# A change to a kernel

A Trainium2 kernel in Tile for eight cores. Each change is traced through the code before it is run; then its result is given, and at the end why.

## The inputs

From the reference program:

~~~python
kernel_name = 'mk_perceiver_d1_seqx_r2_31ae89'
~~~

The reference program's inputs, by name, type and shape, before any split over the cores:

~~~text
x: bfloat16 [16, 128, 512]
ctx_1024: bfloat16 [16, 2048, 512]
L0_attn_Wq_down: bfloat16 [512, 1024]
L0_attn_Wk_down: bfloat16 [512, 1024]
L0_attn_Wv_down: bfloat16 [512, 1024]
L0_attn_Wq_up_c: bfloat16 [64, 16]
L0_attn_Wq_up_e: bfloat16 [64, 16]
L0_attn_Wk_up_c: bfloat16 [64, 16]
L0_attn_Wk_up_e: bfloat16 [64, 16]
L0_attn_Wv_up: bfloat16 [64, 32]
L0_attn_Wc: bfloat16 [512, 512]
L0_ffn_Wr: bfloat16 [8, 512]
L0_ffn_A: bfloat16 [8, 64, 512]
L0_ffn_Bw: bfloat16 [8, 512, 64]
~~~

## The kernel

This version passes the check below.

~~~python
import math
import numpy as np
from concourse import mybir
A8 = ("core_a", "core_b", "hbm")
A4 = ("core_a", "core_b")
BF = mybir.dt.bfloat16
F16 = mybir.dt.float16
F32 = mybir.dt.float32
AF = mybir.ActivationFunctionType
OP = mybir.AluOpType
X = mybir.AxisListType.X
ALL = [list(range(8))]
def input_shard_spec():
    return {
        "x": (A8, None, None),
        "ctx_1024": (A8, None, None),
        "L0_attn_Wq_down": (None, A8),
        "L0_attn_Wk_down": (None, A8),
        "L0_attn_Wv_down": (None, A8),
        "L0_ffn_A": (A4, None, "hbm"),
        "L0_ffn_Bw": (A4, "hbm", None),
    }
def _rope_tables():
    inv = 1.0 / 10000.0 ** (np.arange(0, 16, 2, dtype=np.float32) / 16)
    f = np.arange(128, dtype=np.float32)[:, None] * inv[None, :]
    emb = np.concatenate([f, f], -1)
    c, s = np.cos(emb), np.sin(emb)
    s[:, 0::2] *= -1.0
    return np.concatenate([c, s], -1).astype(np.float32)
def kernel(tc, ins, outs):
    nc = tc.nc
    out = outs[0]
    V, S, G, T = nc.vector, nc.scalar, nc.gpsimd, nc.tensor
    scale = 1.0 / math.sqrt(32.0)
    with (
        tc.sbuf_pool(name="const", bufs=1) as cp,
        tc.sbuf_pool(name="work", bufs=2) as wp,
        tc.sbuf_pool(name="stat", bufs=4) as st,
        tc.psum_pool(name="tcp", bufs=2) as tcp,
        tc.psum_pool(name="tpp", bufs=2) as tpp,
        tc.psum_pool(name="mpp", bufs=3) as mpp,
        tc.psum_pool(name="opp", bufs=1) as opp,
    ):
        S.preload_act_table_set("natural_log_exp_and_others")
        xs = cp.tile([128, 2, 512], BF, name="xs")
        nc.sync.dma_start(out=xs[:], in_=ins["x"].rearrange("b t d -> t b d"))
        cx = [[cp.tile([128, 4, 512], BF, name=f"cx{b}{c}") for c in range(4)] for b in range(2)]
        def load_ctx(b, c):
            nc.sync.dma_start(
                out=cx[b][c][:],
                in_=ins["ctx_1024"][b, 512 * c:512 * c + 512, :].rearrange("(p a) d -> p a d", p=128),
            )
        load_ctx(0, 0)
        load_ctx(0, 1)
        wd = cp.tile([128, 3, 4, 128], BF, name="wd")
        for i, n in enumerate("qkv"):
            nc.sync.dma_start(out=wd[:, i], in_=ins[f"L0_attn_W{n}_down"].rearrange("(j p) h -> p j h", p=128))
        load_ctx(0, 2)
        load_ctx(0, 3)
        fa = cp.tile([128, 256], BF, name="fa")
        nc.sync.dma_start(out=fa[:], in_=ins["L0_ffn_A"].rearrange("e r h -> (e r) h"))
        fb = cp.tile([128, 2, 2, 64], BF, name="fb")
        for e in range(2):
            nc.sync.dma_start(out=fb[:, :, e, :], in_=ins["L0_ffn_Bw"][e].rearrange("(k p) r -> p k r", p=128))
        for c in range(4):
            load_ctx(1, c)
        wc = cp.tile([128, 4, 512], BF, name="wc")
        nc.sync.dma_start(out=wc[:], in_=ins["L0_attn_Wc"].rearrange("(j p) d -> p j d", p=128))
        ib = cp.tile([128, 128], BF, name="ib")
        V.memset(ib[:], 0.0)
        G.affine_select(out=ib[:], in_=ib[:], compare_op=OP.not_equal, fill=1.0, base=0,
                        pattern=[[-1, 128]], channel_multiplier=1)
        up = cp.tile([128, 3, 32], BF, name="up")
        G.dma_start(out=up[0:64, 0, 0:16], in_=ins["L0_attn_Wq_up_c"][:, :])
        G.dma_start(out=up[0:64, 0, 16:32], in_=ins["L0_attn_Wq_up_e"][:, :])
        G.dma_start(out=up[0:64, 1, 0:16], in_=ins["L0_attn_Wk_up_c"][:, :])
        G.dma_start(out=up[0:64, 1, 16:32], in_=ins["L0_attn_Wk_up_e"][:, :])
        G.dma_start(out=up[0:64, 2, :], in_=ins["L0_attn_Wv_up"][:, :])
        upb = cp.tile([128, 3, 64], BF, name="upb")
        G.memset(upb[:], 0.0)
        ih = cp.tile([128, 128], F16, name="ih")
        V.tensor_copy(ih[:], ib[:])
        eps = cp.tile([128, 1], F32, name="eps")
        V.memset(eps[:], 1e-5)
        rope = cp.tile([128, 32], F32, name="rope")
        G.dma_start(out=rope[:], in_=nc.inline_tensor(_rope_tables(), name="rope_tab")[:, :])
        wr = cp.tile([8, 512], BF, name="wr")
        G.dma_start(out=wr[:], in_=ins["L0_ffn_Wr"][:, :])
        G.dma_start(out=up[64:128], in_=up[0:64])
        mask = cp.tile([128, 4, 128], BF, name="mask")
        G.memset(mask[:], 0.0)
        G.affine_select(out=mask[:], in_=mask[:], compare_op=OP.is_ge, fill=-1e30, base=0,
                        pattern=[[0, 4], [-1, 128]], channel_multiplier=1)
        vaug = [cp.tile([128, 16, 33], F16, name=f"vaug{b}") for b in range(2)]
        for b in range(2):
            G.memset(vaug[b][:, :, 32:33], 1.0)
        for hp in range(2):
            G.tensor_copy(upb[64 * hp:64 * hp + 64, :, 32 * hp:32 * hp + 32], up[64 * hp:64 * hp + 64])
        def layernorm(dst, src):
            s6 = st.tile([128, 6], F32, name="s6")
            V.bn_stats(out=s6[:], in_=src)
            mv = st.tile([128, 2], F32, name="mv")
            V.bn_aggr(out=mv[:], in_=s6[:])
            ls = st.tile([128, 1], F32, name="ls")
            S.activation(ls[:], mv[:, 1:2], AF.Ln, bias=eps[:], scale=1.0)
            rs = st.tile([128, 1], F32, name="rs")
            S.activation(rs[:], ls[:], AF.Exp, scale=-0.5)
            V.tensor_scalar(out=dst, in0=src, scalar1=mv[:, 0:1], scalar2=rs[:], op0=OP.subtract, op1=OP.mult)
        def transpose4(dst, src, ident, dt, eng):
            tp = tpp.tile([128, 512], dt, name="tp")
            for j in range(4):
                T.transpose(tp[:, 128 * j:128 * j + 128], src(j), ident[:])
            if eng is S:
                S.copy(dst, tp[:])
            else:
                eng.tensor_copy(dst, tp[:])
        xnT = []
        for b in range(2):
            xn = wp.tile([128, 512], F16, name="xn")
            layernorm(xn[:], xs[:, b])
            t = cp.tile([128, 512], F16, name=f"xnT{b}")
            transpose4(t[:], lambda j: xn[:, 128 * j:128 * j + 128], ih, F16, V)
            xnT.append(t)
        wsend = cp.tile([128, 1280], F16, name="wsend")
        wall = cp.tile([128, 8, 1280], F16, name="wall")
        def prep_weights():
            wdT = cp.tile([128, 3, 512], BF, name="wdT")
            for i in range(3):
                transpose4(wdT[:, i], lambda j: wd[:, i, j, :], ib, BF, S)
            for i in range(3):
                mm = mpp.tile([128, 512], F32, name="mm")
                for j in range(4):
                    T.matmul(mm[:, 64 * j:64 * j + 64], wdT[:, i, 128 * j:128 * j + 128], upb[:, i, :],
                             start=True, stop=True)
                V.tensor_copy(wsend[:, 256 * i:256 * i + 256], mm[:, 0:256])
            tp = tpp.tile([128, 512], BF, name="tp")
            for k in range(2):
                T.transpose(tp[:, 128 * k:128 * k + 128], fa[:, 128 * k:128 * k + 128], ib[:])
            for k in range(2):
                T.transpose(tp[:, 256 + 128 * k:384 + 128 * k], fb[:, k].rearrange("p e r -> p (e r)"), ib[:])
            V.tensor_copy(wsend[:, 768:1280], tp[:])
            with tc.collective(replica_groups=ALL, shared_outs=[wall[:]], sems=1) as cc:
                (recv,) = cc.sems
                inc = cc.remote_dma_broadcast_einops(wall[:], wsend[:], remote_sem=recv, repeat="R p f -> S p R f")
                cc.wait_inc(recv, inc, acquire=[wall[:]])
        wrT = cp.tile([128, 4, 8], BF, name="wrT")
        def prep_router():
            tp = tpp.tile([128, 512], BF, name="tp")
            for j in range(4):
                T.transpose(tp[:, 8 * j:8 * j + 8], wr[:, 128 * j:128 * j + 128], ib[0:8, 0:8])
            V.tensor_copy(wrT[:].rearrange("p a b -> p (a b)"), tp[:, 0:32])
        state = [dict() for _ in range(2)]
        def xattn_chunk(b, c):
            s = state[b]
            cxt = cx[b][c]
            cT = wp.tile([128, 4, 512], BF, name="cT")
            for hf in range(2):
                tp = tcp.tile([128, 1024], BF, name="tc")
                for k in range(8):
                    j, a = 2 * hf + k // 4, k % 4
                    T.transpose(tp[:, 128 * k:128 * k + 128], cxt[:, a, 128 * j:128 * j + 128], ib[:])
                dst = cT[:, 2 * hf:2 * hf + 2, :].rearrange("p a b -> p (a b)")
                if hf == 0:
                    V.tensor_copy(dst, tp[:])
                else:
                    S.copy(dst, tp[:])
            sp = mpp.tile([128, 512], F32, name="mm")
            for j in range(4):
                T.matmul(sp[:], xnT[b][:, 128 * j:128 * j + 128], cT[:, j, :], start=(j == 0), stop=(j == 3))
            nm = st.tile([128, 1], F32, name="nm")
            V.tensor_reduce(out=nm[:], in_=sp[:], axis=X, op=OP.max, negate=True)
            if c > 0:
                nm2 = st.tile([128, 1], F32, name="nm2")
                V.tensor_tensor(out=nm2[:], in0=nm[:], in1=s["nm"][:], op=OP.min)
                nm = nm2
                al = st.tile([128, 1], F32, name="al")
                S.activation(al[:], s["nm"][:], AF.Exp, bias=nm[:], scale=-1.0)
            s["nm"] = nm
            P = wp.tile([128, 512], F16, name="P")
            z = st.tile([128, 1], F32, name="z")
            S.activation(P[:], sp[:], AF.Exp, bias=nm[:], scale=1.0, accum_out=z[:])
            if c > 0:
                z2 = st.tile([128, 1], F32, name="z2")
                V.scalar_tensor_tensor(out=z2[:], in0=s["z"][:], scalar=al[:], in1=z[:], op0=OP.mult, op1=OP.add)
                z = z2
            s["z"] = z
            pT = wp.tile([128, 512], F16, name="pT")
            transpose4(pT[:], lambda a: P[:, 128 * a:128 * a + 128], ih, F16, V)
            o = opp.tile([128, 512], F32, name="o")
            for a in range(4):
                T.matmul(o[:], pT[:, 128 * a:128 * a + 128], cxt[:, a, :], start=(a == 0), stop=(a == 3))
            acc = wp.tile([128, 512], F32, name=f"acc{b}")
            if c == 0:
                S.copy(acc[:], o[:])
            else:
                V.scalar_tensor_tensor(out=acc[:], in0=s["acc"][:], scalar=al[:], in1=o[:], op0=OP.mult, op1=OP.add)
            s["acc"] = acc
            if c == 3:
                rz = st.tile([128, 1], F32, name="rz")
                V.reciprocal(rz[:], z[:])
                x1 = wp.tile([128, 512], F32, name="x1")
                V.scalar_tensor_tensor(out=x1[:], in0=acc[:], scalar=rz[:], in1=xs[:, b], op0=OP.mult, op1=OP.add)
                s["x1"] = x1
        def tail(b):
            s = state[b]
            x1 = s["x1"]
            xn = wp.tile([128, 512], F16, name="xn")
            layernorm(xn[:], x1[:])
            x1T = wp.tile([128, 512], F16, name="x1T")
            transpose4(x1T[:], lambda j: xn[:, 128 * j:128 * j + 128], ih, F16, V)
            qkT = []
            for i in range(3):
                mm = mpp.tile([128, 512], F32, name="mm")
                for j in range(4):
                    T.matmul(mm[:], x1T[:, 128 * j:128 * j + 128],
                             wall[:, :, 256 * i + 64 * j:256 * i + 64 * j + 64], start=(j == 0), stop=(j == 3))
                m3 = mm[:].rearrange("p (h d) -> p h d", d=32)
                if i == 2:
                    S.copy(vaug[b][:, :, 0:32], m3)
                    continue
                q = wp.tile([128, 16, 32], F16, name=f"q{i}")
                S.copy(q[:, :, 0:16], m3[:, :, 0:16])
                t1 = wp.tile([128, 16, 16], F16, name="t1")
                t2 = wp.tile([128, 16, 16], F16, name="t2")
                cb = rope[:, 0:16].unsqueeze(1).to_broadcast([128, 16, 16])
                V.tensor_tensor(out=t1[:], in0=m3[:, :, 16:32], in1=cb, op=OP.mult)
                for par in range(2):
                    sb_ = rope[:, 16 + par:32:2].unsqueeze(1).to_broadcast([128, 16, 8])
                    V.tensor_tensor(out=t2[:, :, par::2], in0=m3[:, :, 17 - par:32:2], in1=sb_, op=OP.mult)
                V.tensor_tensor(out=q[:, :, 16:32], in0=t1[:], in1=t2[:], op=OP.add)
                qT = wp.tile([128, 512], F16, name=f"qT{i}")
                transpose4(qT[:], lambda j: q[:, 4 * j:4 * j + 4, :].rearrange("p h d -> p (h d)"), ih, F16,
                           V if i else S)
                qkT.append(qT)
            qT, kT = qkT
            yn = wp.tile([128, 4, 4, 32], F16, name="yn")
            for gp in range(2):
                yp = mpp.tile([128, 2, 4, 33], F32, name="mm")
                for gi in range(2):
                    g = 2 * gp + gi
                    mm = mpp.tile([128, 4, 128], F32, name="mm")
                    T.matmul(mm[:].rearrange("p a b -> p (a b)"), ib[:], mask[:].rearrange("p a b -> p (a b)"),
                             start=True, stop=False)
                    r = slice(32 * g, 32 * g + 32)
                    for bb in range(4):
                        T.matmul(mm[:, bb, :], qT[r, 128 * bb:128 * bb + 128], kT[r, 128 * bb:128 * bb + 128],
                                 start=False, stop=(bb == 3), tile_position=(32 * g, 0))
                    mx = st.tile([128, 4], F32, name="mx")
                    V.tensor_reduce(out=mx[:], in_=mm[:], axis=X, op=OP.max)
                    nmx = st.tile([128, 4], F32, name="nmx")
                    V.tensor_scalar(out=nmx[:], in0=mx[:], scalar1=-scale, scalar2=None, op0=OP.mult)
                    p = wp.tile([128, 4, 128], F16, name="p")
                    for bb in range(4):
                        S.activation(p[:, bb, :], mm[:, bb, :], AF.Exp, bias=nmx[:, bb:bb + 1], scale=scale)
                    pT = wp.tile([128, 512], F16, name="pT2")
                    transpose4(pT[:], lambda a: p[:, a, :], ih, F16, V)
                    for bb in range(4):
                        T.matmul(yp[:, gi, bb, :], pT[:, 128 * bb:128 * bb + 128], vaug[b][:, 4 * bb + g, :],
                                 start=True, stop=True)
                rz = st.tile([128, 2, 4, 1], F32, name="rzy")
                V.reciprocal(rz[:], yp[:, :, :, 32:33])
                V.tensor_tensor(out=yn[:, :, 2 * gp:2 * gp + 2, :].rearrange("p b g d -> p g b d"),
                                in0=yp[:, :, :, 0:32], in1=rz[:].to_broadcast([128, 2, 4, 32]), op=OP.mult)
            yT = wp.tile([128, 512], F16, name="yT")
            transpose4(yT[:], lambda j: yn[:, j].rearrange("p g d -> p (g d)"), ih, F16, V)
            mm = mpp.tile([128, 512], F32, name="mm")
            for j in range(4):
                T.matmul(mm[:], yT[:, 128 * j:128 * j + 128], wc[:, j, :], start=(j == 0), stop=(j == 3))
            x2 = wp.tile([128, 512], F32, name="x2")
            V.tensor_tensor(out=x2[:], in0=mm[:], in1=x1[:], op=OP.add)
            xn2 = wp.tile([128, 512], F16, name="xn2")
            layernorm(xn2[:], x2[:])
            r2 = wp.tile([128, 512], F32, name="r2")
            G.tensor_tensor(out=r2[:], in0=x2[:], in1=xn2[:], op=OP.add)
            x2T = wp.tile([128, 512], F16, name="x2T")
            transpose4(x2T[:], lambda j: xn2[:, 128 * j:128 * j + 128], ih, F16, V)
            lg = mpp.tile([128, 8], F32, name="mm")
            for j in range(4):
                T.matmul(lg[:], x2T[:, 128 * j:128 * j + 1].to_broadcast([128, 128]), wrT[:, j, :],
                         start=(j == 0), stop=(j == 3))
            m8 = st.tile([128, 8], F32, name="m8")
            V.max(out=m8[:], in_=lg[:])
            ge = st.tile([128, 8], F32, name="ge")
            V.tensor_scalar(out=ge[:], in0=lg[:], scalar1=m8[:, 0:1], scalar2=None, op0=OP.subtract)
            ex = st.tile([128, 8], F32, name="ex")
            S.activation(ex[:], ge[:], AF.Exp)
            gs = st.tile([128, 8], F32, name="gs")
            gz = st.tile([128, 1], F32, name="gz")
            V.scalar_tensor_tensor(out=gs[:], in0=lg[:], scalar=m8[:, 1:2], in1=ex[:], op0=OP.is_ge, op1=OP.mult,
                                   accum_out=gz[:])
            gr = st.tile([128, 1], F32, name="gr")
            V.reciprocal(gr[:], gz[:])
            gc = st.tile([128, 4], F32, name="gc")
            for hp in range(2):
                r = slice(64 * hp, 64 * hp + 64)
                V.tensor_scalar(out=gc[r, :], in0=gs[r, hp::2], scalar1=gr[r, :], scalar2=None, op0=OP.mult)
            mid = mpp.tile([128, 4, 128], F32, name="mm")
            for c in range(4):
                for j in range(4):
                    T.matmul(mid[:, c, :], wall[:, 2 * c + j // 2, 768 + 128 * (j % 2):896 + 128 * (j % 2)],
                             x2T[:, 128 * j:128 * j + 128], start=(j == 0), stop=(j == 3))
            mg = wp.tile([128, 4, 128], F16, name="mg")
            V.tensor_tensor(out=mg[:], in0=mid[:], in1=gc[:].unsqueeze(2).to_broadcast([128, 4, 128]), op=OP.mult)
            fo = mpp.tile([128, 2, 256], F32, name="mm")
            for c in range(4):
                T.matmul(fo[:], mg[:, c, :], wall[:, 2 * c:2 * c + 2, 1024:1280], start=(c == 0), stop=(c == 3))
            res = wp.tile([128, 512], BF, name="res")
            V.tensor_tensor(out=res[:], in0=fo[:].rearrange("p a b -> p (a b)"), in1=r2[:], op=OP.add)
            ob = cp.tile([128, 8, 512], BF, name=f"ob{b}")
            with tc.collective(replica_groups=ALL, shared_outs=[ob[:]], sems=1) as cc:
                (recv,) = cc.sems
                inc = cc.remote_dma_broadcast_einops(ob[:], res[:], remote_sem=recv, repeat="R p f -> S p R f")
                cc.wait_inc(recv, inc, acquire=[ob[:]])
            nc.sync.dma_start(out=out.rearrange("(r b) t d -> b t r d", b=2)[b], in_=ob[:])
        for c in range(4):
            xattn_chunk(0, c)
        prep_weights()
        prep_router()
        for c in range(4):
            xattn_chunk(1, c)
        tail(0)
        tail(1)
~~~

## The check

Each version is built for the chip and then run in the instruction-level simulator with its race detector on. The run must end, and the outputs must be finite and agree with the reference within bounds. A version can fail by a data race, a semaphore race, a deadlock, NaN or inf, wrong values, a read of memory that it has not written, or a refusal by the build. The simulator fills memory that was never written with NaN and refuses most reads of bytes that still belong to an earlier tile. Tile gives a tile its slot at its first write; tiles of one tag take their slots in the order in which the code first writes them, while other ready work may be reordered; a deadlock over slots is found when the kernel is built. The race detector takes semaphore waits and drains, with what follows from them, as order. Queue order serves between TensorE's matmuls and transposes, except in the row-tile case below; on another engine it does not order a compute instruction's write after an earlier compute instruction's read, whatever the distance. It also counts as data races, when nothing orders them, two engines on one PSUM bank and 32-partition quadrant, reads included; two matmuls from different row tiles of one tiling mode into one bank and quadrant; and two Pool instructions in which different Q7 cores both read or both write the same 16 partitions, the cores being counted from each operand's start partition. A wait on an engine's compute instruction covers its earlier compute instructions. Most reads of SBUF or PSUM bytes last written under another tensor's name are refused, padding included.

## Change 1, to the kernel above

~~~diff
--- before.py
+++ after.py
@@ -1,3 +1,4 @@
+import heapq
 import math
 import numpy as np
 from concourse import mybir
@@ -27,23 +28,35 @@
     c, s = np.cos(emb), np.sin(emb)
     s[:, 0::2] *= -1.0
     return np.concatenate([c, s], -1).astype(np.float32)
+def _merge(gens):
+    heap = [(t, i, g) for i, (t, g) in enumerate(gens)]
+    heapq.heapify(heap)
+    while heap:
+        t, i, g = heapq.heappop(heap)
+        try:
+            dt = next(g)
+        except StopIteration:
+            continue
+        heapq.heappush(heap, (t + (dt or 0.0), i, g))
 def kernel(tc, ins, outs):
     nc = tc.nc
     out = outs[0]
     V, S, G, T = nc.vector, nc.scalar, nc.gpsimd, nc.tensor
+    ET = mybir.EngineType
     scale = 1.0 / math.sqrt(32.0)
     with (
         tc.sbuf_pool(name="const", bufs=1) as cp,
         tc.sbuf_pool(name="work", bufs=2) as wp,
         tc.sbuf_pool(name="stat", bufs=4) as st,
-        tc.psum_pool(name="tcp", bufs=2) as tcp,
-        tc.psum_pool(name="tpp", bufs=2) as tpp,
-        tc.psum_pool(name="mpp", bufs=3) as mpp,
-        tc.psum_pool(name="opp", bufs=1) as opp,
+        tc.psum_pool(name="spp", bufs=1) as spp,
+        tc.psum_pool(name="gpp", bufs=4) as gpp,
     ):
         S.preload_act_table_set("natural_log_exp_and_others")
         xs = cp.tile([128, 2, 512], BF, name="xs")
         nc.sync.dma_start(out=xs[:], in_=ins["x"].rearrange("b t d -> t b d"))
+        wd = cp.tile([128, 3, 4, 128], BF, name="wd")
+        for i, n in enumerate("qkv"):
+            nc.sync.dma_start(out=wd[:, i], in_=ins[f"L0_attn_W{n}_down"].rearrange("(j p) h -> p j h", p=128))
         cx = [[cp.tile([128, 4, 512], BF, name=f"cx{b}{c}") for c in range(4)] for b in range(2)]
         def load_ctx(b, c):
             nc.sync.dma_start(
@@ -52,9 +65,6 @@
             )
         load_ctx(0, 0)
         load_ctx(0, 1)
-        wd = cp.tile([128, 3, 4, 128], BF, name="wd")
-        for i, n in enumerate("qkv"):
-            nc.sync.dma_start(out=wd[:, i], in_=ins[f"L0_attn_W{n}_down"].rearrange("(j p) h -> p j h", p=128))
         load_ctx(0, 2)
         load_ctx(0, 3)
         fa = cp.tile([128, 256], BF, name="fa")
@@ -62,41 +72,52 @@
         fb = cp.tile([128, 2, 2, 64], BF, name="fb")
         for e in range(2):
             nc.sync.dma_start(out=fb[:, :, e, :], in_=ins["L0_ffn_Bw"][e].rearrange("(k p) r -> p k r", p=128))
-        for c in range(4):
-            load_ctx(1, c)
         wc = cp.tile([128, 4, 512], BF, name="wc")
-        nc.sync.dma_start(out=wc[:], in_=ins["L0_attn_Wc"].rearrange("(j p) d -> p j d", p=128))
+        up = cp.tile([128, 3, 32], BF, name="up")
+        for i, lo, n in ((0, 0, "Wq_up_c"), (0, 16, "Wq_up_e"), (1, 0, "Wk_up_c"), (1, 16, "Wk_up_e"), (2, 0, "Wv_up")):
+            w = ins["L0_attn_" + n]
+            G.dma_start(out=up[0:64, i, lo:lo + w.shape[1]], in_=w[:, :])
+        G.dma_start(out=up[64:128], in_=up[0:64])
         ib = cp.tile([128, 128], BF, name="ib")
         V.memset(ib[:], 0.0)
         G.affine_select(out=ib[:], in_=ib[:], compare_op=OP.not_equal, fill=1.0, base=0,
                         pattern=[[-1, 128]], channel_multiplier=1)
-        up = cp.tile([128, 3, 32], BF, name="up")
-        G.dma_start(out=up[0:64, 0, 0:16], in_=ins["L0_attn_Wq_up_c"][:, :])
-        G.dma_start(out=up[0:64, 0, 16:32], in_=ins["L0_attn_Wq_up_e"][:, :])
-        G.dma_start(out=up[0:64, 1, 0:16], in_=ins["L0_attn_Wk_up_c"][:, :])
-        G.dma_start(out=up[0:64, 1, 16:32], in_=ins["L0_attn_Wk_up_e"][:, :])
-        G.dma_start(out=up[0:64, 2, :], in_=ins["L0_attn_Wv_up"][:, :])
         upb = cp.tile([128, 3, 64], BF, name="upb")
-        G.memset(upb[:], 0.0)
+        V.memset(upb[:], 0.0)
         ih = cp.tile([128, 128], F16, name="ih")
         V.tensor_copy(ih[:], ib[:])
         eps = cp.tile([128, 1], F32, name="eps")
         V.memset(eps[:], 1e-5)
+        for hp in range(2):
+            G.tensor_copy(upb[64 * hp:64 * hp + 64, :, 32 * hp:32 * hp + 32], up[64 * hp:64 * hp + 64])
         rope = cp.tile([128, 32], F32, name="rope")
         G.dma_start(out=rope[:], in_=nc.inline_tensor(_rope_tables(), name="rope_tab")[:, :])
         wr = cp.tile([8, 512], BF, name="wr")
         G.dma_start(out=wr[:], in_=ins["L0_ffn_Wr"][:, :])
-        G.dma_start(out=up[64:128], in_=up[0:64])
         mask = cp.tile([128, 4, 128], BF, name="mask")
         G.memset(mask[:], 0.0)
         G.affine_select(out=mask[:], in_=mask[:], compare_op=OP.is_ge, fill=-1e30, base=0,
                         pattern=[[0, 4], [-1, 128]], channel_multiplier=1)
+        maskT = cp.tile([128, 4, 128], BF, name="maskT")
+        G.memset(maskT[:], 0.0)
+        G.affine_select(out=maskT[:], in_=maskT[:], compare_op=OP.is_ge, fill=-1e30, base=0,
+                        pattern=[[0, 4], [1, 128]], channel_multiplier=-1)
+        noh = cp.tile([128, 8, 128], BF, name="noh")
+        G.memset(noh[:], 0.0)
+        G.affine_select(out=noh[:], in_=noh[:], compare_op=OP.not_equal, fill=-1.0, base=0,
+                        pattern=[[-1, 8], [0, 128]], channel_multiplier=1)
         vaug = [cp.tile([128, 16, 33], F16, name=f"vaug{b}") for b in range(2)]
+        mxb = [[cp.tile([128, 128], BF, name=f"mxb{b}{i}") for i in range(2)] for b in range(2)]
         for b in range(2):
             G.memset(vaug[b][:, :, 32:33], 1.0)
-        for hp in range(2):
-            G.tensor_copy(upb[64 * hp:64 * hp + 64, :, 32 * hp:32 * hp + 32], up[64 * hp:64 * hp + 64])
-        def layernorm(dst, src):
+            for i in range(2):
+                G.memset(mxb[b][i][:], 0.0)
+        def cpy(eng, dst, src):
+            if eng is S:
+                S.copy(dst, src)
+            else:
+                eng.tensor_copy(dst, src)
+        def ln_stats(src):
             s6 = st.tile([128, 6], F32, name="s6")
             V.bn_stats(out=s6[:], in_=src)
             mv = st.tile([128, 2], F32, name="mv")
@@ -105,118 +126,125 @@
             S.activation(ls[:], mv[:, 1:2], AF.Ln, bias=eps[:], scale=1.0)
             rs = st.tile([128, 1], F32, name="rs")
             S.activation(rs[:], ls[:], AF.Exp, scale=-0.5)
+            return mv, rs
+        def layernorm(dst, src):
+            mv, rs = ln_stats(src)
             V.tensor_scalar(out=dst, in0=src, scalar1=mv[:, 0:1], scalar2=rs[:], op0=OP.subtract, op1=OP.mult)
         def transpose4(dst, src, ident, dt, eng):
-            tp = tpp.tile([128, 512], dt, name="tp")
+            tp = gpp.tile([128, 512], dt, name="g")
             for j in range(4):
                 T.transpose(tp[:, 128 * j:128 * j + 128], src(j), ident[:])
-            if eng is S:
-                S.copy(dst, tp[:])
-            else:
-                eng.tensor_copy(dst, tp[:])
-        xnT = []
-        for b in range(2):
+            cpy(eng, dst, tp[:])
+        xr = [cp.tile([128, 16, 128], F16, name=f"xr{b}") for b in range(2)]
+        def prep_x(b):
             xn = wp.tile([128, 512], F16, name="xn")
             layernorm(xn[:], xs[:, b])
-            t = cp.tile([128, 512], F16, name=f"xnT{b}")
-            transpose4(t[:], lambda j: xn[:, 128 * j:128 * j + 128], ih, F16, V)
-            xnT.append(t)
-        wsend = cp.tile([128, 1280], F16, name="wsend")
-        wall = cp.tile([128, 8, 1280], F16, name="wall")
+            yield 2.0
+            xv = xn[:].rearrange("p (c i s) -> p c i s", c=8, s=2)
+            for h in range(2):
+                tp = gpp.tile([128, 8, 128], F16, name="g")
+                for k in range(8):
+                    c, s = (8 * h + k) // 2, k % 2
+                    T.transpose(tp[:, k, :], xv[:, c, :, s].unsqueeze(1).to_broadcast([128, 4, 32]), ih[:])
+                cpy(S if h else V, xr[b][:, 8 * h:8 * h + 8, :], tp[:])
+                yield 1.0
+        wsend = cp.tile([128, 768], F16, name="wsend")
+        wall = cp.tile([128, 8, 768], F16, name="wall")
+        fsend = cp.tile([128, 512], F16, name="fsend")
+        fall = cp.tile([128, 8, 512], F16, name="fall")
+        def gather(dst, src):
+            with tc.collective(replica_groups=ALL, shared_outs=[dst[:]], sems=1) as cc:
+                (recv,) = cc.sems
+                inc = cc.remote_dma_broadcast_einops(dst[:], src[:], remote_sem=recv, repeat="R p f -> S p R f")
+                cc.wait_inc(recv, inc, acquire=[dst[:]])
         def prep_weights():
             wdT = cp.tile([128, 3, 512], BF, name="wdT")
             for i in range(3):
-                transpose4(wdT[:, i], lambda j: wd[:, i, j, :], ib, BF, S)
+                transpose4(wdT[:, i], lambda j: wd[:, i, j, :], ib, BF, V if i == 1 else S)
+                yield 0.5
             for i in range(3):
-                mm = mpp.tile([128, 512], F32, name="mm")
+                mm = gpp.tile([128, 512], F32, name="g")
                 for j in range(4):
                     T.matmul(mm[:, 64 * j:64 * j + 64], wdT[:, i, 128 * j:128 * j + 128], upb[:, i, :],
                              start=True, stop=True)
-                V.tensor_copy(wsend[:, 256 * i:256 * i + 256], mm[:, 0:256])
-            tp = tpp.tile([128, 512], BF, name="tp")
+                cpy(V if i == 1 else S, wsend[:, 256 * i:256 * i + 256], mm[:, 0:256])
+            gather(wall, wsend)
+            yield 0.5
+        wrT = cp.tile([128, 4, 8], BF, name="wrT")
+        def prep_ffn():
+            tp = gpp.tile([128, 512], BF, name="g")
             for k in range(2):
                 T.transpose(tp[:, 128 * k:128 * k + 128], fa[:, 128 * k:128 * k + 128], ib[:])
             for k in range(2):
                 T.transpose(tp[:, 256 + 128 * k:384 + 128 * k], fb[:, k].rearrange("p e r -> p (e r)"), ib[:])
-            V.tensor_copy(wsend[:, 768:1280], tp[:])
-            with tc.collective(replica_groups=ALL, shared_outs=[wall[:]], sems=1) as cc:
-                (recv,) = cc.sems
-                inc = cc.remote_dma_broadcast_einops(wall[:], wsend[:], remote_sem=recv, repeat="R p f -> S p R f")
-                cc.wait_inc(recv, inc, acquire=[wall[:]])
-        wrT = cp.tile([128, 4, 8], BF, name="wrT")
-        def prep_router():
-            tp = tpp.tile([128, 512], BF, name="tp")
+            cpy(S, fsend[:], tp[:])
+            tp = gpp.tile([128, 512], BF, name="g")
             for j in range(4):
                 T.transpose(tp[:, 8 * j:8 * j + 8], wr[:, 128 * j:128 * j + 128], ib[0:8, 0:8])
-            V.tensor_copy(wrT[:].rearrange("p a b -> p (a b)"), tp[:, 0:32])
+            cpy(S, wrT[:].rearrange("p a b -> p (a b)"), tp[:, 0:32])
+            gather(fall, fsend)
+            yield 1.0
         state = [dict() for _ in range(2)]
-        def xattn_chunk(b, c):
-            s = state[b]
-            cxt = cx[b][c]
-            cT = wp.tile([128, 4, 512], BF, name="cT")
-            for hf in range(2):
-                tp = tcp.tile([128, 1024], BF, name="tc")
-                for k in range(8):
-                    j, a = 2 * hf + k // 4, k % 4
-                    T.transpose(tp[:, 128 * k:128 * k + 128], cxt[:, a, 128 * j:128 * j + 128], ib[:])
-                dst = cT[:, 2 * hf:2 * hf + 2, :].rearrange("p a b -> p (a b)")
-                if hf == 0:
-                    V.tensor_copy(dst, tp[:])
-                else:
-                    S.copy(dst, tp[:])
-            sp = mpp.tile([128, 512], F32, name="mm")
-            for j in range(4):
-                T.matmul(sp[:], xnT[b][:, 128 * j:128 * j + 128], cT[:, j, :], start=(j == 0), stop=(j == 3))
+        def xattn(b):
+            sp = spp.tile([128, 4, 512], F32, name="sp")
+            nm4 = st.tile([128, 4], F32, name="nm4")
+            for c in range(4):
+                ct = wp.tile([128, 4, 8, 32, 2], BF, name="ct")
+                V.transpose(ct[:].rearrange("p a c j s -> p (a c j s)").bitcast(F32),
+                            cx[b][c][:].rearrange("p a d -> p (a d)").bitcast(F32))
+                for k in range(16):
+                    for g in range(4):
+                        r = slice(32 * g, 32 * g + 32)
+                        T.matmul(sp[:, g, 128 * c:128 * c + 128], xr[b][r, k, :], ct[r, :, k // 2, :, k % 2],
+                                 start=(k == 0), stop=(k == 15), tile_position=(32 * g, 0))
+                V.tensor_reduce(out=nm4[:, c:c + 1], in_=sp[:, :, 128 * c:128 * c + 128],
+                                axis=mybir.AxisListType.XY, op=OP.max, negate=True)
+                yield 1.6
             nm = st.tile([128, 1], F32, name="nm")
-            V.tensor_reduce(out=nm[:], in_=sp[:], axis=X, op=OP.max, negate=True)
-            if c > 0:
-                nm2 = st.tile([128, 1], F32, name="nm2")
-                V.tensor_tensor(out=nm2[:], in0=nm[:], in1=s["nm"][:], op=OP.min)
-                nm = nm2
-                al = st.tile([128, 1], F32, name="al")
-                S.activation(al[:], s["nm"][:], AF.Exp, bias=nm[:], scale=-1.0)
-            s["nm"] = nm
-            P = wp.tile([128, 512], F16, name="P")
+            V.tensor_reduce(out=nm[:], in_=nm4[:], axis=X, op=OP.min)
+            P = wp.tile([128, 16, 4, 32], F16, name="P")
+            z4 = st.tile([128, 4], F32, name="z4")
+            for c in range(4):
+                S.activation(P[:, 4 * c:4 * c + 4].rearrange("p a g j -> p g a j"),
+                             sp[:, :, 128 * c:128 * c + 128].rearrange("p g (a j) -> p g a j", j=32),
+                             AF.Exp, bias=nm[:], scale=1.0, accum_out=z4[:, c:c + 1])
+            yield 1.0
+            o = gpp.tile([128, 512], F32, name="g")
+            for c in range(4):
+                pT = wp.tile([128, 512], F16, name="pT")
+                transpose4(pT[:], lambda a: P[:, 4 * c + a].rearrange("p g j -> p (g j)"), ih, F16,
+                           V if b == 0 else S)
+                for a in range(4):
+                    T.matmul(o[:], pT[:, 128 * a:128 * a + 128], cx[b][c][:, a, :],
+                             start=(c == 0 and a == 0), stop=(c == 3 and a == 3))
+                yield 1.0
             z = st.tile([128, 1], F32, name="z")
-            S.activation(P[:], sp[:], AF.Exp, bias=nm[:], scale=1.0, accum_out=z[:])
-            if c > 0:
-                z2 = st.tile([128, 1], F32, name="z2")
-                V.scalar_tensor_tensor(out=z2[:], in0=s["z"][:], scalar=al[:], in1=z[:], op0=OP.mult, op1=OP.add)
-                z = z2
-            s["z"] = z
-            pT = wp.tile([128, 512], F16, name="pT")
-            transpose4(pT[:], lambda a: P[:, 128 * a:128 * a + 128], ih, F16, V)
-            o = opp.tile([128, 512], F32, name="o")
-            for a in range(4):
-                T.matmul(o[:], pT[:, 128 * a:128 * a + 128], cxt[:, a, :], start=(a == 0), stop=(a == 3))
-            acc = wp.tile([128, 512], F32, name=f"acc{b}")
-            if c == 0:
-                S.copy(acc[:], o[:])
-            else:
-                V.scalar_tensor_tensor(out=acc[:], in0=s["acc"][:], scalar=al[:], in1=o[:], op0=OP.mult, op1=OP.add)
-            s["acc"] = acc
-            if c == 3:
-                rz = st.tile([128, 1], F32, name="rz")
-                V.reciprocal(rz[:], z[:])
-                x1 = wp.tile([128, 512], F32, name="x1")
-                V.scalar_tensor_tensor(out=x1[:], in0=acc[:], scalar=rz[:], in1=xs[:, b], op0=OP.mult, op1=OP.add)
-                s["x1"] = x1
+            V.tensor_reduce(out=z[:], in_=z4[:], axis=X, op=OP.add)
+            rz = st.tile([128, 1], F32, name="rz")
+            V.reciprocal(rz[:], z[:])
+            x1 = wp.tile([128, 512], F32, name="x1")
+            V.scalar_tensor_tensor(out=x1[:], in0=o[:], scalar=rz[:], in1=xs[:, b], op0=OP.mult, op1=OP.add)
+            state[b]["x1"] = x1
+            yield 0.8
         def tail(b):
             s = state[b]
             x1 = s["x1"]
             xn = wp.tile([128, 512], F16, name="xn")
             layernorm(xn[:], x1[:])
+            yield 2.2
             x1T = wp.tile([128, 512], F16, name="x1T")
             transpose4(x1T[:], lambda j: xn[:, 128 * j:128 * j + 128], ih, F16, V)
-            qkT = []
+            yield 0.8
+            qn = []
             for i in range(3):
-                mm = mpp.tile([128, 512], F32, name="mm")
+                mm = gpp.tile([128, 512], F32, name="g")
                 for j in range(4):
                     T.matmul(mm[:], x1T[:, 128 * j:128 * j + 128],
                              wall[:, :, 256 * i + 64 * j:256 * i + 64 * j + 64], start=(j == 0), stop=(j == 3))
                 m3 = mm[:].rearrange("p (h d) -> p h d", d=32)
                 if i == 2:
                     S.copy(vaug[b][:, :, 0:32], m3)
+                    yield 0.5
                     continue
                 q = wp.tile([128, 16, 32], F16, name=f"q{i}")
                 S.copy(q[:, :, 0:16], m3[:, :, 0:16])
@@ -228,53 +256,77 @@
                     sb_ = rope[:, 16 + par:32:2].unsqueeze(1).to_broadcast([128, 16, 8])
                     V.tensor_tensor(out=t2[:, :, par::2], in0=m3[:, :, 17 - par:32:2], in1=sb_, op=OP.mult)
                 V.tensor_tensor(out=q[:, :, 16:32], in0=t1[:], in1=t2[:], op=OP.add)
+                qn.append(q)
+                yield 0.9
+            qkT = []
+            for i in range(2):
                 qT = wp.tile([128, 512], F16, name=f"qT{i}")
-                transpose4(qT[:], lambda j: q[:, 4 * j:4 * j + 4, :].rearrange("p h d -> p (h d)"), ih, F16,
-                           V if i else S)
+                transpose4(qT[:], lambda j: qn[i][:, 4 * j:4 * j + 4, :].rearrange("p h d -> p (h d)"), ih, F16, S)
                 qkT.append(qT)
+                yield 0.6
             qT, kT = qkT
             yn = wp.tile([128, 4, 4, 32], F16, name="yn")
             for gp in range(2):
-                yp = mpp.tile([128, 2, 4, 33], F32, name="mm")
                 for gi in range(2):
                     g = 2 * gp + gi
-                    mm = mpp.tile([128, 4, 128], F32, name="mm")
+                    r = slice(32 * g, 32 * g + 32)
+                    mm = gpp.tile([128, 4, 128], F32, name="g")
                     T.matmul(mm[:].rearrange("p a b -> p (a b)"), ib[:], mask[:].rearrange("p a b -> p (a b)"),
                              start=True, stop=False)
-                    r = slice(32 * g, 32 * g + 32)
                     for bb in range(4):
                         T.matmul(mm[:, bb, :], qT[r, 128 * bb:128 * bb + 128], kT[r, 128 * bb:128 * bb + 128],
                                  start=False, stop=(bb == 3), tile_position=(32 * g, 0))
-                    mx = st.tile([128, 4], F32, name="mx")
-                    V.tensor_reduce(out=mx[:], in_=mm[:], axis=X, op=OP.max)
-                    nmx = st.tile([128, 4], F32, name="nmx")
-                    V.tensor_scalar(out=nmx[:], in0=mx[:], scalar1=-scale, scalar2=None, op0=OP.mult)
-                    p = wp.tile([128, 4, 128], F16, name="p")
+                    V.tensor_reduce(out=mxb[b][gp][:, 4 * gi:4 * gi + 4], in_=mm[:], axis=X, op=OP.max)
+                    yield 0.6
+                tp = gpp.tile([128, 128], BF, name="g")
+                T.transpose(tp[:], mxb[b][gp][:], ib[:])
+                mxT = wp.tile([128, 128], BF, name="mxT")
+                V.tensor_copy(mxT[:], tp[:])
+                yield 0.3
+                yp = gpp.tile([128, 2, 4, 33], F32, name="g")
+                pTs = []
+                for gi in range(2):
+                    g = 2 * gp + gi
+                    r = slice(32 * g, 32 * g + 32)
+                    mm = gpp.tile([128, 4, 128], F32, name="g")
+                    T.matmul(mm[:].rearrange("p a b -> p (a b)"), ib[:], maskT[:].rearrange("p a b -> p (a b)"),
+                             start=True, stop=False)
                     for bb in range(4):
-                        S.activation(p[:, bb, :], mm[:, bb, :], AF.Exp, bias=nmx[:, bb:bb + 1], scale=scale)
-                    pT = wp.tile([128, 512], F16, name="pT2")
-                    transpose4(pT[:], lambda a: p[:, a, :], ih, F16, V)
+                        T.matmul(mm[:, bb, :], kT[r, 128 * bb:128 * bb + 128], qT[r, 128 * bb:128 * bb + 128],
+                                 start=False, stop=False, tile_position=(32 * g, 0))
                     for bb in range(4):
-                        T.matmul(yp[:, gi, bb, :], pT[:, 128 * bb:128 * bb + 128], vaug[b][:, 4 * bb + g, :],
+                        T.matmul(mm[:, bb, :], noh[:, 4 * gi + bb, :], mxT[:], start=False, stop=(bb == 3))
+                    pT = wp.tile([128, 4, 128], F16, name="pT2")
+                    S.activation(pT[:], mm[:], AF.Exp, scale=scale)
+                    pTs.append(pT)
+                    yield 0.6
+                for gi in range(2):
+                    for bb in range(4):
+                        T.matmul(yp[:, gi, bb, :], pTs[gi][:, bb, :], vaug[b][:, 4 * bb + 2 * gp + gi, :],
                                  start=True, stop=True)
                 rz = st.tile([128, 2, 4, 1], F32, name="rzy")
                 V.reciprocal(rz[:], yp[:, :, :, 32:33])
                 V.tensor_tensor(out=yn[:, :, 2 * gp:2 * gp + 2, :].rearrange("p b g d -> p g b d"),
                                 in0=yp[:, :, :, 0:32], in1=rz[:].to_broadcast([128, 2, 4, 32]), op=OP.mult)
+                yield 0.7
             yT = wp.tile([128, 512], F16, name="yT")
             transpose4(yT[:], lambda j: yn[:, j].rearrange("p g d -> p (g d)"), ih, F16, V)
-            mm = mpp.tile([128, 512], F32, name="mm")
+            yield 0.6
+            mm = gpp.tile([128, 512], F32, name="g")
             for j in range(4):
                 T.matmul(mm[:], yT[:, 128 * j:128 * j + 128], wc[:, j, :], start=(j == 0), stop=(j == 3))
             x2 = wp.tile([128, 512], F32, name="x2")
             V.tensor_tensor(out=x2[:], in0=mm[:], in1=x1[:], op=OP.add)
+            yield 1.5
             xn2 = wp.tile([128, 512], F16, name="xn2")
             layernorm(xn2[:], x2[:])
+            yield 2.2
             r2 = wp.tile([128, 512], F32, name="r2")
             G.tensor_tensor(out=r2[:], in0=x2[:], in1=xn2[:], op=OP.add)
             x2T = wp.tile([128, 512], F16, name="x2T")
             transpose4(x2T[:], lambda j: xn2[:, 128 * j:128 * j + 128], ih, F16, V)
-            lg = mpp.tile([128, 8], F32, name="mm")
+            yield 0.6
+            lg = gpp.tile([128, 8], F32, name="g")
             for j in range(4):
                 T.matmul(lg[:], x2T[:, 128 * j:128 * j + 1].to_broadcast([128, 128]), wrT[:, j, :],
                          start=(j == 0), stop=(j == 3))
@@ -294,29 +346,40 @@
             for hp in range(2):
                 r = slice(64 * hp, 64 * hp + 64)
                 V.tensor_scalar(out=gc[r, :], in0=gs[r, hp::2], scalar1=gr[r, :], scalar2=None, op0=OP.mult)
-            mid = mpp.tile([128, 4, 128], F32, name="mm")
+            mid = gpp.tile([128, 4, 128], F32, name="g")
             for c in range(4):
                 for j in range(4):
-                    T.matmul(mid[:, c, :], wall[:, 2 * c + j // 2, 768 + 128 * (j % 2):896 + 128 * (j % 2)],
+                    T.matmul(mid[:, c, :], fall[:, 2 * c + j // 2, 128 * (j % 2):128 + 128 * (j % 2)],
                              x2T[:, 128 * j:128 * j + 128], start=(j == 0), stop=(j == 3))
+            yield 1.5
             mg = wp.tile([128, 4, 128], F16, name="mg")
             V.tensor_tensor(out=mg[:], in0=mid[:], in1=gc[:].unsqueeze(2).to_broadcast([128, 4, 128]), op=OP.mult)
-            fo = mpp.tile([128, 2, 256], F32, name="mm")
-            for c in range(4):
-                T.matmul(fo[:], mg[:, c, :], wall[:, 2 * c:2 * c + 2, 1024:1280], start=(c == 0), stop=(c == 3))
+            fo = gpp.tile([128, 2, 256], F32, name="g")
+            for c in range(4):
+                T.matmul(fo[:], mg[:, c, :], fall[:, 2 * c:2 * c + 2, 256:512], start=(c == 0), stop=(c == 3))
+            yield 1.4
             res = wp.tile([128, 512], BF, name="res")
             V.tensor_tensor(out=res[:], in0=fo[:].rearrange("p a b -> p (a b)"), in1=r2[:], op=OP.add)
             ob = cp.tile([128, 8, 512], BF, name=f"ob{b}")
-            with tc.collective(replica_groups=ALL, shared_outs=[ob[:]], sems=1) as cc:
-                (recv,) = cc.sems
-                inc = cc.remote_dma_broadcast_einops(ob[:], res[:], remote_sem=recv, repeat="R p f -> S p R f")
-                cc.wait_inc(recv, inc, acquire=[ob[:]])
+            gather(ob, res)
             nc.sync.dma_start(out=out.rearrange("(r b) t d -> b t r d", b=2)[b], in_=ob[:])
-        for c in range(4):
-            xattn_chunk(0, c)
-        prep_weights()
-        prep_router()
-        for c in range(4):
-            xattn_chunk(1, c)
-        tail(0)
-        tail(1)
+            yield 0.6
+        def load_rest():
+            for c in range(4):
+                V.memset(cx[1][c][:, 0, 0:1], 0.0)
+                load_ctx(1, c)
+            nc.sync.dma_start(out=wc[:], in_=ins["L0_attn_Wc"].rearrange("(j p) d -> p j d", p=128))
+            yield 0.1
+        def batch(b):
+            yield from xattn(b)
+            yield from tail(b)
+        with tc.manual_schedule(engines={ET.PE, ET.Activation, ET.DVE}):
+            _merge([
+                (4.0, prep_x(0)),
+                (6.5, prep_weights()),
+                (8.8, load_rest()),
+                (8.0, prep_x(1)),
+                (8.2, batch(0)),
+                (14.0, prep_ffn()),
+                (18.0, batch(1)),
+            ])
~~~

### Trace

1. The diff in order, without judgement.
 - Helper `_merge`: a heap over (time, index, generator).
 - Pools: `spp` (bufs=1) and `gpp` (bufs=4, tag "g") replace four PSUM pools.
 - Loads: `wd` moves ahead of the `cx` loads; `cx[1]` and `wc` move to `load_rest`; the `up` DMAs become a loop; `upb` is zeroed on VectorE.
 - New constants: `maskT`, `noh`, `mxb`.
 - `prep_x` fills `xr[b]` [128,16,128]; the gather splits into `wall` (768) and `fall` (512).
 - `xattn` uses a VectorE block transpose and row-tiled matmuls into `sp` [128,4,512].
 - `tail` computes transposed scores and subtracts the maximum through `noh`/`mxT`.
 - Everything is merged under `manual_schedule` for PE, Activation and DVE.

2. PSUM space. `sp` is 4*512*4 = 8192 bytes, four banks. Each "g" tile is at most 2048 bytes: [128,8,128] F16 is 2048, and `yp` is 1056. Four slots give four banks. The total is 8 of 8, which fits exactly.

3. Does the block transpose feed the right contraction? `ct` is 4*8*32*2 = 2048 bf16, or 1024 fp32 words, in 32 blocks of 32. Block (a,c) in quadrant g gives `ct[32g+i, a, c, j, s]` = ctx(p=32g+j, a, d=64c+2i+s). The Trainium skill says VectorE transposes 32x32 blocks independently, which is what this needs. `xv` splits d as (c i s) with sizes 8, 32, 2, and the broadcast [128,4,32] repeats the 32 values into all four quadrants. So `xr[32g+i, k]` holds d=64(k//2)+2i+k%2. For k=0 this is c=0, s=0; for k=7, c=3, s=1; for k=15, c=7, s=1. The operands agree, and 16*32 = 512 covers every d.

4. Do row tiles meet in one bank? `sp[:, g, 128*c:...]` has a pitch of 2048 bytes per g, so row tile 32g writes only bank g. The four concurrent tiles use four banks. `start=(k == 0)` for chunk 1 clears the bits of the whole bank g, but chunk 0 has ended at k=15 and its data stay. The reduction of chunk c and the matmuls of c+1 share banks on different engines; the tile dependencies order same-bank access, so there is no collision.

5. Softmax layout. Column 32a+j of chunk c in bank g is token (p=32g+j, a). The Exp writes `P[:, 4c+a, g, j]`; the transpose of `(g j)` puts p on partitions, against `cx[b][c][:, a, :]`. `nm4` holds negated maxima and min gives -max over all four chunks. `z4` is summed. `o` starts at c=0,a=0 and stops at c=3,a=3, with its own slot, so the transposes between do not clear its bits.

6. Program order of producers, from the merge times. `prep_x(0)` runs at 4, 6 and 7, before `xattn(0)` at 8.2. `prep_weights` runs at 6.5, 7, 7.5 and gathers at 8.0; `load_rest` at 8.8; `prep_x(1)` at 8, 10, 11; `prep_ffn` at 14; batch 1 begins at 18. Batch 0 runs its chunks at 8.2, 9.8, 11.4, 13.0, the Exp at 14.6, `o` at 15.6 to 18.6, x1 at 19.6, and the tail at 20.4. `wall`, `wc`, `wrT`, `fall`, `xr[1]` and `cx[1]` are all written in code order before their reads. The one-element memset on `cx[1]` is followed by a DMA over the full tile, a tracked write after write.

7. Can the merged order starve a slot? `sp(1)` is first written at 18.0, while the last read of `sp(0)` is issued at 14.6. For "g": `o(0)` lives 15.6 to 19.6; `o(1)` from 25.4 to 29.4. Tail 0 then holds one transient at a time, since its `mm` readers come before the yields. `mid(0)` is written at 38.6 and read at 40.1, and `fo(0)` spans 40.1 to 41.5, beside one transient of tail 1. Even within a segment the peak stays at or below three of four. `yp` is named before two `mm` tiles but gets its slot at its first matmul, after their Exps.

8. "pT2" has two slots and both live across yields, so overlapping tails would want four. Tail 0 allocates its last pair at 31.8 and 32.4 and consumes it at 33.0. Tail 1 is 9.8 later: its first pair comes at 38.2. No overlap. `ct`, `P`, `xn`, `x1`, `x2` and `yn` need at most one live tile per batch, within two slots.

9. Transposed causal scores. `maskT` keeps zero where column minus partition is non-negative, that is query at least key; others get -1e30. `noh[p,k,m]` is -1 only where p==k, so the matmul adds -`mxT[4gi+bb, query]` to every key row. `mxb` columns 8 to 127 are zeroed, so all 128 rows read are written. The bf16 rounding of the maximum is a common factor per query and cancels in numerator and ones column. The accumulation order is full array, row tile 32g, full array, all without a second start. The two full-array matmuls use another tiling mode than the row tiles, and only one row tile enters the bank. The bits set by the mask matmul cover the bank, so the later ones add.

10. Operand legality. `V.tensor_reduce` to a bf16 `mxb` is a max, not an accumulation. PSUM writes by TensorE are fp32, or transposes with the input dtype. The 3-D broadcast input of `T.transpose` has 128 free elements, matching the identity and the 128 output partitions. The fp32 bitcast of `ct` has 1024 aligned words. These forms depend on the builder, and nothing printed refuses them.

11. Pool and collectives. `upb` is now zeroed on VectorE, so both copies wait across engines; the two copies cover partitions 0-63 and 64-127, disjoint. `mxb`, `maskT` and `noh` are separate tiles. `gather` gives each call its own semaphore and destination, and all cores issue the calls in one order. SBUF is about 103 KiB of constants plus some 60 KiB of work tiles, clear of about 208 KiB.

12. Weighing. No step ends in a failure. The riskiest new access is the row-tiled write `sp[:, g, ...]`, closed by g being the bank index. Next is the merged slot order, closed by the 9.8 offset between the tails. What remains is builder acceptance of the broadcast transpose and the fp32 block transpose. The forecast is a pass.

Verdict before the run: it passes the check (chance of passing: 77 in 100).

### Result

The version was refused by the build.

~~~text
AssertionError: matmul: the stationary operand (lhsT) lowers to [[512, 128], [0, 4], [2, 32]], which must be a [K, M] pattern with exactly one free dimension (got 3 dims including the partition dim); slice or rearrange lhsT so its free dims merge (the compiler back end: "RHS AP can only have one free dimension")
~~~

## Trying a fix

The build refuses a stationary operand with two free dimensions. In `prep_x`, `xv[:, c, :, s].unsqueeze(1).to_broadcast([128, 4, 32])` is the data operand of `T.transpose`. Its [512, 128] is the partition step and count of `xn`, [0, 4] the broadcast, and [2, 32] the stepped values. A step of 0 cannot merge with a step of 2, so two free dimensions remain where one is allowed. The added `T.transpose` line set this off. Step 10 counted only 128 elements. A repair can supply the four repeats as 128 adjacent elements in SBUF. Copying them there keeps full 128-column transposes and the layout of `xr`; four narrow transposes would need new column tiles. The other stationary operands have one free dimension; `ct` is the moving operand.

~~~diff
--- before.py
+++ after.py
@@ -141,10 +141,13 @@
             layernorm(xn[:], xs[:, b])
             yield 2.0
-            xv = xn[:].rearrange("p (c i s) -> p c i s", c=8, s=2)
+            xv = xn[:].rearrange("p (c i s) -> p c s i", c=8, s=2)
+            xw = wp.tile([128, 8, 2, 4, 32], F16, name="xw")
+            for g in range(4):
+                V.tensor_copy(xw[:, :, :, g, :], xv)
             for h in range(2):
                 tp = gpp.tile([128, 8, 128], F16, name="g")
                 for k in range(8):
                     c, s = (8 * h + k) // 2, k % 2
-                    T.transpose(tp[:, k, :], xv[:, c, :, s].unsqueeze(1).to_broadcast([128, 4, 32]), ih[:])
+                    T.transpose(tp[:, k, :], xw[:, c, s].rearrange("p g i -> p (g i)"), ih[:])
                 cpy(S if h else V, xr[b][:, 8 * h:8 * h + 8, :], tp[:])
                 yield 1.0
~~~

Each stationary slice is now one run of 128 F16 elements, and row 32g+i of `xr` at k still holds d=64(k//2)+2i+k%2. The tile `xw` takes 4096 bytes per slot, 8 KiB for two slots, which fits in SBUF; PSUM is untouched. The copies have three free dimensions, as other VectorE operands here have. The main risk is a second fault that the refusal hid, in the fp32 block transpose or the merged slot order. A pass is more likely than not. Chance of passing: 66 in 100.

The patched version passed the check.

The pass confirms that the build takes the flattened slices of `xw` and that no second fault lay behind the refusal; the patched version was not run on a chip. The patch cures the fault. It gives up transposing straight from `xn`, adding four VectorE copies per batch and 8 KiB of work space. Another place to mend is the layernorm's output, which could be written four times, straight into the layout of `xw`; the (c s i) order alone would leave [0, 4] and [1, 32], which do not merge. No run tested that.

## Why change 1 failed

The Trainium skill's TensorE page describes a transpose as `out = in.T @ identity`, so the data are the stationary operand; the build's message allows that operand one free dimension. Two dimensions merge only where the outer step equals the inner step times the inner count, here 64. Before the change, `transpose4` fed `xn[:, 128 * j:128 * j + 128]`, a single run of 128.

On a chip. The build refuses this version, so no program exists and nothing reaches a chip.

The trace in hindsight. Step 10 went wrong. It says: "The 3-D broadcast input of `T.transpose` has 128 free elements, matching the identity and the 128 output partitions." It counted elements and never wrote out steps. Step 3 accepted the same broadcast for its values alone.

The kernel before the change gave a hint: its broadcast stationary operand, `x2T[:, 128 * j:128 * j + 1].to_broadcast([128, 128])`, has one free dimension, and its transposes of 3-D data merge theirs first.

Step 12 did name the broadcast transpose as a remaining risk, yet forecast a pass. The other risk it named, the fp32 block transpose, is unchanged in the patched version and was accepted there. The eight PSUM banks and the 9.8 offset between tails recount correctly. Two counts elsewhere are loose, without changing their conclusions: step 11's constants come to 103,236 bytes per partition, about 101 KiB and not 103 KiB, and step 9's "two full-array matmuls" are five instructions per bank, one with the mask and four with `noh`.

To carry over. When a change feeds a broadcast or strided view to a TensorE transpose or as `lhsT`, write out its [step, count] pairs and check that the free dimensions merge into one; a matching element count is not enough.
